# A change to a kernel

A Trainium2 kernel in raw Bass. Each change is traced through the code before it is run; then its result is given, and at the end why.

## The inputs

From the reference program:

~~~python
kernel_name = 'mk_flamingo_gated_d4_seqx_r8_9c19eb'
~~~

The reference program's inputs, by name, type and shape:

~~~text
x: float32 [8, 128, 128]
ctx_1024: float32 [8, 77, 128]
fside_Bx16xSxS2_0: float32 [8, 16, 128, 77]
fside_SxS2_0: float32 [128, 77]
mask_BxS2_bf0: bool [8, 77]
mask_BxS2_bk1: bool [8, 77]
g_xattn: float32 [4]
g_ffn: float32 [4]
L0_xattn_Wq: float32 [128, 128]
L0_xattn_bq: float32 [128]
L0_xattn_Wk: float32 [128, 128]
L0_xattn_bk: float32 [128]
L0_xattn_Wv: float32 [128, 128]
L0_xattn_bv: float32 [128]
L0_xattn_Wo: float32 [128, 128]
L0_xattn_bo: float32 [128]
L0_ffn_router_w: float32 [128, 7]
L0_ffn_routing_bias: float32 [7]
L0_ffn_shared_gate: float32 [128, 352]
L0_ffn_shared_up: float32 [128, 352]
L0_ffn_shared_down: float32 [352, 128]
L0_ffn_routed_gate: float32 [7, 128, 352]
L0_ffn_routed_up: float32 [7, 128, 352]
L0_ffn_routed_down: float32 [7, 352, 128]
L1_xattn_Wq: float32 [128, 128]
L1_xattn_bq: float32 [128]
L1_xattn_Wk: float32 [128, 128]
L1_xattn_bk: float32 [128]
L1_xattn_Wv: float32 [128, 128]
L1_xattn_bv: float32 [128]
L1_xattn_Wo: float32 [128, 128]
L1_xattn_bo: float32 [128]
L1_ffn_router_w: float32 [128, 8]
L1_ffn_up_w: float32 [7, 128, 512]
L1_ffn_gate_w: float32 [7, 128, 512]
L1_ffn_down_w: float32 [7, 512, 128]
L1_ffn_shared_up_w: float32 [128, 512]
L1_ffn_shared_gate_w: float32 [128, 512]
L1_ffn_shared_down_w: float32 [512, 128]
L2_xattn_ln_gamma: float32 [128]
L2_xattn_ln_beta: float32 [128]
L2_xattn_w_q: float32 [128, 1024]
L2_xattn_w_kv: float32 [128, 2048]
L2_xattn_w_out: float32 [1024, 128]
L2_xattn_b_out: float32 [128]
L2_xattn_gate: float32 [1]
L2_ffn_router_w: float32 [8, 128]
L2_ffn_gate_w: float32 [8, 128, 256]
L2_ffn_gate_b: float32 [8, 256]
L2_ffn_up_w: float32 [8, 128, 256]
L2_ffn_up_b: float32 [8, 256]
L2_ffn_down_w: float32 [8, 256, 128]
L2_ffn_down_b: float32 [8, 128]
L3_xattn_Wq: float32 [128, 512]
L3_xattn_Wkv: float32 [128, 1024]
L3_xattn_Wo: float32 [512, 128]
L3_xattn_ln_x_g: float32 [128]
L3_xattn_ln_x_b: float32 [128]
L3_xattn_ln_l_g: float32 [128]
L3_xattn_ln_l_b: float32 [128]
L3_xattn_ln_o_g: float32 [128]
L3_xattn_ln_o_b: float32 [128]
L3_ffn_W_router: float32 [128, 8]
L3_ffn_b_router: float32 [8]
L3_ffn_W1: float32 [8, 128, 512]
L3_ffn_b1: float32 [8, 512]
L3_ffn_W2: float32 [8, 512, 128]
L3_ffn_b2: float32 [8, 128]
~~~

## The kernel

This version passes the check below. Parts that the changes do not touch are left out, as marked.

~~~python
from contextlib import ExitStack
import concourse.bass as bass
from concourse import mybir
F32 = mybir.dt.float32
BF16 = mybir.dt.bfloat16
F32R = mybir.dt.float32r
U8 = mybir.dt.uint8
ACT = mybir.ActivationFunctionType
ALU = mybir.AluOpType
AX = mybir.AxisListType
B, S, D, SK = 8, 128, 128, 77
SP = SK + 1
T = B * S
HALF = T // 2
E = 8
# ... lines 16 to 24 left out
(BQ0, BK0, BV0, BO0, BQ1, BK1, BV1, BO1, G2, B2, BO2, XG3, XB3, LG3, LB3, OG3, OB3) = range(17)
# ... lines 26 to 31 left out
GX, GF, GATE2, RB0, RB3 = 0, 4, 8, 9, 17
NROW = 25
# ... lines 34 to 51 left out
def build(nc, a, out):
    ctx = ExitStack()
    with ctx:
        def sb(name, shape, dt=F32):
            return ctx.enter_context(nc.sbuf_tensor(name, shape, dt))
# ... lines 57 to 59 left out
        xn = sb("xn", [D, T])
# ... lines 61 to 66 left out
        tg = sb("tg", [128, NROW])
# ... lines 68 to 75 left out
        rw = sb("rw", [D, 4, E])
# ... lines 77 to 89 left out
        sel = sb("sel", [128, E, 128], BF16)
        identb = sb("identb", [128, 128], BF16)
        with ExitStack() as sparse:
# ... lines 93 to 116 left out
            qb = sb_sparse("qb", [128, T], BF16)
            zq = sb_sparse("zq", [128, T], BF16)
            sd = sb_sparse("sd", [128, T])
# ... lines 120 to 124 left out
            fs = sb_sparse("fs", [96, 4, 64])
            f0 = sb_sparse("f0", [32, 4, 64])
        with ExitStack() as dense:
            def sb_dense(name, shape, dt=F32):
                return dense.enter_context(nc.sbuf_tensor(name, shape, dt))
            k1 = sb_dense("k1", [128, B, SK])
            km1 = sb_dense("km1", [128, B, 4, SP])
            v1b = sb_dense("v1b", [SK, B, 128])
            q1 = sb_dense("q1", [128, T])
            p1 = sb_dense("p1", [128, 2, 16, SP])
            pt1 = sb_dense("pt1", [SK, 4, 512])
            neg1 = sb_dense("neg1", [128, 2, 16], F32R)
            sum1 = sb_dense("sum1", [128, 2, 2, 16])
            bh, bl = (sb_dense(k, [128, B, SP], F32R) for k in ("bh", "bl"))
            o41 = sb_dense("o41", [128, 512])
            wo41 = sb_dense("wo41", [128, 4, 128])
        with ExitStack() as wide:
# ... lines 142 to 144 left out
            qw = sb_wide("qw", [128, 8, T])
# ... lines 146 to 151 left out
            kw3 = kw[:].rearrange("p (c b s) -> p c b s", c=4, s=KEYS[3])
            vw2 = vw[0:SK, :].rearrange("p (b n) -> p b n", b=B)
            vc3 = vw[0:SK, 0:4096].rearrange("p (b n) -> p b n", b=B)
            vl3 = vw[:, 4096:8192].rearrange("p (b n) -> p b n", b=B)
        Wh, Wl = ([sb(f"{k}{p}", [128, 1536], F32R) for p in range(2)] for k in ("Wh", "Wl"))
        hh, hl = (sb(k, [128, 4, HALF], F32R) for k in ("hh", "hl"))
        xh, xl = (sb(k, [D, T], F32R) for k in ("xh", "xl"))
        gs = sb("gs", [128, 2, HALF])
        cbs = sb("cbs", [128, 2, HALF])
        tt = sb("tt", [128, 2, HALF])
        hb = sb("hb", [128, 4, HALF])
        rt = sb("rt", [128, 12, B, E])
        rc = sb("rc", [128, 6, B])
        ps = ctx.enter_context(nc.psum_tensor("ps", [128, 8, 512], F32))
# ... lines 166 to 179 left out
        xh_s, xl_s = sem("xh_s"), sem("xl_s")
        wh_s = sem("wh_s")
        wl_s, wd_s = sem("wl_s"), sem("wd_s")
        hh_s, hl_s = sem("hh_s"), sem("hl_s")
        wf_s = sem("wf_s")
        x_rdy = sem("x_rdy")
        c_ps, sq_s, var_ps, ln_s, rs_s, xn_s, aff_s = (sem(n) for n in ("c_ps", "sq_s", "var_ps", "ln_s", "rs_s", "xn_s", "aff_s"))
        un_ps, ua_s, uv_s = sem("un_ps"), sem("ua_s"), sem("uv_s")
        s_ps, tm_s, lw_s, e_s, sw_s, rc_s, p_s = (sem(n) for n in ("s_ps", "tm_s", "lw_s", "e_s", "sw_s", "rc_s", "p_s"))
        pt_ps, pt_s, vf_ps, va_s, vv_s, pv_ps, ot_s, out_ps, y_s = (sem(n) for n in (
# ... lines 190 to 210 left out
        f1_ps, mx_s, m1_ps, e1_s, su_s, sum_s, pn_s = (sem(n) for n in ("f1_ps", "mx_s", "m1_ps", "e1_s", "su_s", "sum_s", "pn_s"))
# ... lines 212 to 219 left out
        LN = []
# ... lines 221 to 224 left out
        def context():
            for i in range(2):
                LN.append((cxf[:, i * CXH:(i + 1) * CXH], cxnf[:, i * CXH:(i + 1) * CXH], CXH, XG3, XB3))
        def ln_pair(src, dst, g=None, b=None):
            at = len(LN)
            for i in range(2):
                LN.append((src[:, i * HALF:(i + 1) * HALF], dst[:, i * HALF:(i + 1) * HALF], HALF, g, b))
            return at
        LN_A, LN_F, LN_Y, TWICE = [], [], None, set()
        for l in range(4):
            LN_A.append(ln_pair(x, xn, *{2: (G2, B2), 3: (LG3, LB3)}.get(l, ())))
            if l >= 2:
# ... lines 237 to 246 stand in the diff
            if LN[u][3] is None:
                eng.wait_ge(xn_s, u + 1)
            else:
                eng.wait_ge(aff_s, AFF[u + 1])
# ... lines 251 to 279 left out
        def _(sp):
# ... lines 281 to 301 left out
            for h in range(2):
                sp.wait_ge(x_rdy, 15 + h)
                sp.dma_start(out[:, h * HALF:(h + 1) * HALF], x[:, h * HALF:(h + 1) * HALF]).then_inc(out_s, 16)
            sp.wait_ge(out_s, 32)
        @block.tensor
        def _(pe):
            def layernorm_centers(u0, ready=lambda i: None):
                for u in (u0, u0 + 1):
                    src, _, n, _, _ = LN[u]
                    ready(u - u0)
                    pe.matmul(ps[:, ln_banks(u)[0], 0:n], center, src, start=True, stop=True).then_inc(c_ps, 1)
            def center_unit(u):
                src, _, n, _, _ = LN[u]
                pe.matmul(ps[:, ln_banks(u)[0], 0:n], center, src, start=True, stop=True).then_inc(c_ps, 1)
            def spread_unit(u):
                n = LN[u][2]
                pe.wait_ge(sq_s, u + 1)
                pe.matmul(ps[:, ln_banks(u)[1], 0:n], mean, sq[:, u % 2, 0:n], start=True, stop=True).then_inc(var_ps, 1)
            def layernorm_spreads(u0):
                for u in (u0, u0 + 1):
                    n = LN[u][2]
                    pe.wait_ge(sq_s, u + 1)
                    pe.matmul(ps[:, ln_banks(u)[1], 0:n], mean, sq[:, u % 2, 0:n], start=True, stop=True).then_inc(var_ps, 1)
# ... lines 325 to 330 stand in the diff
                elif r == 1:
# ... lines 332 to 370 left out
            def scores(l, b):
# ... lines 372 to 375 left out
                pe.wait_ge(lw_s, n)
# ... lines 377 to 416 left out
            def weigh(l, b):
# ... lines 418 to 421 left out
                for h in range(HEADS[l]):
                    a, c = h % 2, h // 2
                    if l == 2:
                        if h % 4 == 0:
                            pe.wait_ge(pt_s, 4 * n + h // 4 + 1)
                        if h == 0:
                            pe.wait_ge(y_s, 2 * B + 1 + n)
# ... lines 429 to 454 left out
            def attention_wide(l):
                pe.wait_ge(ld_wa[l], 16)
                context_unit(l, 0)
                layernorm_centers(LN_A[l], lambda i: pe.wait_ge(x_rdy, 4 * l - 1 + i))
# ... lines 459 to 471 left out
                for b in range(B):
# ... lines 473 to 476 left out
                    if b:
# ... lines 478 to 488 stand in the diff
                pe.wait_ge(ld_wa[0], 16)
# ... lines 490 to 503 left out
            def sparse_queries():
                for h in range(2):
                    ln_done(pe, LN_A[0] + h)
                    pe.wait_ge(kall_s, h + 1)
                    pe.matmul(ps[:, 6 + h, :], wa[0][:, 0:128], xn[:, h * HALF:h * HALF + HALF], start=True, stop=True).then_inc(qall_ps, 1)
# ... lines 509 to 515 left out
            def spreads_of_scores():
# ... lines 517 to 522 left out
                for h in range(2):
                    pe.wait_ge(zq_s, h + 1)
                    pe.matmul(ps[:, 6 + h, :], same[:], zq[:, h * HALF:h * HALF + HALF], start=True, stop=True).then_inc(r2_ps, 1)
# ... lines 526 to 675 left out
            def dense_queries():
                for h in range(2):
                    ln_done(pe, LN_A[1] + h)
                    pe.wait_ge(k1_s, h + 1)
                    pe.matmul(ps[:, 6 + h, :], wa[1][:, 0:128], xn[:, h * HALF:h * HALF + HALF], start=True, stop=True).then_inc(q1_ps, 1)
            def dense_scores(b, h):
# ... lines 682 to 684 left out
                if b:
                    pe.wait_ge(e1_s, 2 * b - 1 + h)
# ... lines 687 to 720 left out
            def dense_project(b):
                pe.wait_ge(o41_s, b + 1)
                pe.wait_ge(wo1_s, 1)
                pe.wait_ge(y_s, 1 + B + b)
# ... lines 725 to 727 left out
            def attention_dense():
# ... lines 729 to 734 left out
                for b in range(1, B + 1):
                    if b < B:
                        dense_scores(b, 0)
                    dense_turn(b - 1, 0)
                    dense_turn(b - 1, 1)
# ... lines 740 to 752 stand in the diff
                    pe.wait_ge(ld_wa[0], 16)
                    attention_sparse()
# ... lines 755 to 757 left out
                    return
                attention_wide(l)
# ... lines 760 to 766 stand in the diff
                def spread(j, b):
                    pe.wait_ge(cbs_s, 4 * j + (2 * E * l + b + 1))
                    j, b = (j + b // 4, b % 4) if isinstance(j, int) else (j, b)
                    e = 2 * j + b // 2
                    w = sel[:, e, :] if isinstance(e, int) else sel[:, bass.ds(e, 1), :].rearrange("p a n -> p (a n)")
                    pe.matmul(ps[:, 6 + b % 2, :], w, cT3[:, b % 2 * HALF:b % 2 * HALF + HALF], start=True, stop=True).then_inc(cb_ps, 1)
                def gate_up(j, k):
                    p, h, c = place(k)
                    if k % (2 * n) == 0:
                        pe.wait_ge(wl_s, 2 * j + (E * l + k // (2 * n) + 1))
                    if k == n and isinstance(j, int) and j == 0:
                        pe.wait_ge(xl_s, 2 * l + 2)
                    pe.wait_ge(h_s, j * NU + (U0[l] + k + 1))
                    hs = slice(h * HALF, h * HALF + HALF)
                    for q in range(2 if GATED[l] else 1):
                        ws = slice(q * up + c * 128, q * up + c * 128 + 128)
                        o = ps[:, 2 * q + k % 2, :]
                        pe.matmul(o, Wh[p][:, ws], xh[:, hs], start=True, stop=False)
                        pe.matmul(o, Wh[p][:, ws], xl[:, hs], start=False, stop=False)
                        m = pe.matmul(o, Wl[p][:, ws], xh[:, hs], start=False, stop=True)
                    m.then_inc(gu_ps, 1)
# ... lines 788 to 805 left out
                def step(j, i, last=False):
# ... lines 807 to 809 left out
                    if k < NU or not last:
                        gate_up(j, k)
                    if i < NU or not last:
# ... lines 813 to 825 stand in the diff
                c3b = ps[:, 5, :].bitcast(BF16)
                for t in range(B):
                    m = pe.transpose(c3b[0:32, t * 128:t * 128 + 128], c3[:, t, :], identb[:])
# ... lines 829 to 840 left out
            for l in range(4):
# ... lines 842 to 845 left out
                elif l == 1:
# ... lines 847 to 856 stand in the diff
            def layernorm_squares(u0):
                for u in (u0, u0 + 1):
                    n = LN[u][2]
                    act.wait_ge(c_ps, u + 1)
                    act.activation(sq[:, u % 2, 0:n], ps[:, ln_banks(u)[0], 0:n], ACT.Square).then_inc(sq_s, 1)
            def layernorm(u0):
                layernorm_squares(u0)
                layernorm_rest(u0)
            def square_unit(u):
                n = LN[u][2]
                act.wait_ge(c_ps, u + 1)
                act.activation(sq[:, u % 2, 0:n], ps[:, ln_banks(u)[0], 0:n], ACT.Square).then_inc(sq_s, 1)
            def root_unit(u):
                n = LN[u][2]
                act.wait_ge(var_ps, u + 1)
                scale, bias = (1.0 + EPS, eps2) if u in TWICE else (1.0, eps)
                act.activation(lnv[:, u % 2, 0:n], ps[:, ln_banks(u)[1], 0:n], ACT.Ln, scale=scale, bias=bias[:, 0:1]).then_inc(ln_s, 1)
                act.wait_ge(ln_s, u + 1)
                act.activation(rstd[:, u % 2, 0:n], lnv[:, u % 2, 0:n], ACT.Exp, scale=-0.5).then_inc(rs_s, 1)
# ... lines 876 to 878 left out
            def context_unit(l, r):
# ... lines 880 to 892 left out
                act.activation(dst, src, ACT.Copy).then_inc(ua_s, 1)
            def token_unit(l, h, k):
                act.wait_ge(un_ps, UNIT0[l] + SHADOW[l] + 4 * h + k + 1)
                if l == 3 and k < 2:
                    dst = kw3[:, 2 * k:2 * k + 2, 4 * h:4 * h + 4, SK:SK + S]
                    act.activation(dst, ps[:, 6:8, :].rearrange("p i (b s) -> p i b s", s=S), ACT.Copy).then_inc(ua_s, 1)
                else:
                    c = 2 * k if l == 2 else 2 * (k - 2)
                    act.activation(qw[:, c:c + 2, h * HALF:h * HALF + HALF], ps[:, 6:8, :], ACT.Copy, scale=QSCALE[l]).then_inc(ua_s, 1)
            def gap_unit(l):
                act.wait_ge(un_ps, UNIT0[l] + GAP[l] + 1)
                if l == 2:
                    act.activation(vw2[:, 2, :], ps[0:SK, 6:8, :], ACT.Copy).then_inc(ua_s, 1)
                else:
                    act.activation(vl3[:, 0:2, :], ps[:, 6:8, :], ACT.Copy).then_inc(ua_s, 1)
            def late_values(l, b):
                act.wait_ge(vf_ps, LATE0[l] + LATE[l] * b + 1)
                if l == 2:
                    act.activation(vw2[:, b + AHEAD[l], 0:512], ps[0:SK, 7, :], ACT.Copy).then_inc(va_s, 1)
                else:
                    act.activation(vl3[:, b + AHEAD[l], :], ps[:, 6, :], ACT.Copy).then_inc(va_s, 1)
            def exps(l, b):
                n, W_ = B * (l - 2) + b, HEADS[l] * KEYS[l]
                act.wait_ge(lw_s, n + 1)
                act.activation(pw[:, b % 3, 0:W_], pw[:, b % 3, 0:W_], ACT.Exp).then_inc(e_s, 1)
            def turned(l, b, k):
                n, rows = B * (l - 2) + b, (S if l == 3 and k % 2 else SK)
                act.wait_ge(pt_ps, 4 * n + k + 1)
                act.wait_ge(pv_ps, parts_of(l, b))
                act.activation(pt[0:rows, k * 512:k * 512 + 512], ps[0:rows, 4 + k % 2, :], ACT.Copy).then_inc(pt_s, 1)
            def projected(l, b):
                act.wait_ge(out_ps, B * (l - 2) + b + 1)
                if l < 3:
# ... lines 926 to 931 stand in the diff
                layernorm_rest(LN_A[l])
# ... lines 933 to 941 left out
                for b in range(B):
                    turned(l, b, 0)
                    turned(l, b, 1)
                    if b:
# ... lines 946 to 957 stand in the diff
                for h in range(2):
# ... lines 959 to 961 left out
            def sparse_guess(h):
                act.wait_ge(r2_s, h + 1)
                half = sd[:, h * HALF:h * HALF + HALF]
                act.activation(half, half, ACT.Ln, scale=8 ** -0.5 / SK, bias=tiny[:, 0:1]).then_inc(gl_s, 1)
                act.wait_ge(gl_s, h + 1)
                act.activation(half, half, ACT.Exp, scale=0.5).then_inc(ge_s, 1)
                act.wait_ge(ge_s, h + 1)
                act.activation(half, half, ACT.Identity, bias=shift[:, 0:1]).then_inc(gd_s, 1)
            def sparse_queries():
                act.wait_ge(kt_ps, 1)
                act.activation(kt[:, 0:4, :], ps[0:SK, 2, :], ACT.Copy).then_inc(kta_s, 1)
                for h in range(2):
                    act.wait_ge(qall_ps, h + 1)
                    act.activation(qall[:, h * HALF:h * HALF + HALF], ps[:, 6 + h, :], ACT.Identity, bias=v1(BQ0)).then_inc(qall_s, 1)
                    act.activation(qb[:, h * HALF:h * HALF + HALF], ps[:, 6 + h, :], ACT.Identity, bias=v1(BQ0)).then_inc(qb_s, 1)
                sparse_guess(0)
                for h in range(2):
                    act.wait_ge(vall_ps, h + 1)
                    act.activation(vall[:, 4 * h:4 * h + 4, :], ps[0:SK, 4 + h, :], ACT.Copy).then_inc(vall_s, 1)
# ... lines 981 to 1007 left out
            def sparse_projected(b):
                act.wait_ge(op_ps, b + 1)
                act.activation(y[:, b * S:b * S + S], ps[:, 7, 0:128], ACT.Identity, bias=v1(BO0)).then_inc(y_s, 1)
# ... lines 1011 to 1047 left out
            def dense_inputs():
# ... lines 1049 to 1053 left out
                act.activation(bh[:], bias1[:], ACT.Copy).then_inc(bh_s, 1)
            def dense_queries():
                for h in range(2):
                    act.wait_ge(q1_ps, h + 1)
                    act.activation(q1[:, h * HALF:h * HALF + HALF], ps[:, 6 + h, :], ACT.Identity, bias=v1(BQ1)).then_inc(q1_s, 1)
            def dense_exp(b, h):
# ... lines 1060 to 1062 left out
                act.activation(p1[:, b % 2, 8 * h:8 * h + 8, :].rearrange("p (u h) s -> p u (h s)", u=2), ps[:, 2 * h:2 * h + 2, 0:4 * SP],
                               ACT.Exp).then_inc(e1_s, 1)
            def dense_turned(b, g):
# ... lines 1066 to 1068 left out
                act.activation(pt1[:, g, :], ps[0:SK, 4, :], ACT.Copy).then_inc(ta1_s, 1)
# ... lines 1070 to 1074 left out
            def dense_projected(b):
                act.wait_ge(op1_ps, b + 1)
                act.activation(y[:, b * S:b * S + S], ps[:, 7, 0:128], ACT.Identity, bias=v1(BO1)).then_inc(y_s, 1)
            def attention_dense():
# ... lines 1079 to 1081 left out
                for b in range(1, B + 1):
                    if b >= 2:
                        dense_weighed(b - 2)
# ... lines 1085 to 1096 stand in the diff
                    attention_sparse()
                    return
                if l == 1:
                    attention_dense()
                    return
# ... lines 1102 to 1111 stand in the diff
                    act.preload_act_table(ACT.Silu)
                NU = 4 * n
# ... lines 1114 to 1136 left out
                def high(j, i):
# ... lines 1138 to 1142 left out
                    act.activation(hh[:, i % 4, :], hb[:, i % 4, :], ACT.Copy).then_inc(hh_s, 1)
                def shares(j, b):
                    act.wait_ge(cb_ps, 4 * j + (2 * E * l + b + 1))
                    act.wait_ge(t_sum, 4 * j + (2 * E * l + b + 1))
                    act.activation(cbs[:, b % 2, :], ps[:, 6 + b % 2, :], ACT.Copy).then_inc(cbs_s, 1)
# ... lines 1148 to 1163 left out
            act.activation(tg[:], row[:], ACT.Tanh).then_inc(tanh_s, 1)
            act.wait_ge(init_v, 8)
            for l in range(4):
# ... lines 1167 to 1171 left out
                elif l == 1:
                    layernorm_squares(LN_A[1])
# ... lines 1174 to 1183 stand in the diff
            g.sem_inc(dn_ps, 4)
            g.sem_inc(h_s, 2)
# ... lines 1186 to 1189 left out
            g.sem_inc(y_s, 1)
            def wide_shares(l, b):
# ... lines 1192 to 1194 left out
                g.tensor_tensor(P, P, col[:, b % 3, 2, 0:h].unsqueeze(2).to_broadcast([128, h, nk]), ALU.mult).then_inc(p_s, 1)
# ... lines 1196 to 1211 left out
            def sparse_guess(b):
# ... lines 1213 to 1216 left out
                g.tensor_tensor(gm[:, b % 4, :, :], sd[:, b * S:b * S + S].unsqueeze(1).to_broadcast([128, 4, 128]),
                                pick1.unsqueeze(2).to_broadcast([128, 4, 128]), ALU.mult).then_inc(gm_s, 1)
            def tables():
                g.wait_ge(ld_t, 16 * len(TABLES))
                g.memset(bias1[:, :, SK:SP], NEG)
                g.tensor_scalar(bias1[:, :, 0:SK], pad[:], NEG, None, ALU.mult).then_inc(tab_s, 1)
                g.wait_ge(tab_s, 1)
                g.tensor_tensor(bias1[:, :, 0:SK], bias1[:, :, 0:SK], fside[:].unsqueeze(1).to_broadcast([128, B, SK]), ALU.add).then_inc(tab_s, 1)
                g.tensor_scalar(mrow[:], keep[0:1], -1.0, MASKED, ALU.add, ALU.mult).then_inc(tab_s, 1)
            def sparse_queries(b):
# ... lines 1227 to 1230 left out
                g.tensor_tensor(qm[:, b % 4, :, :], qall[:, b * S:b * S + S].unsqueeze(1).to_broadcast([128, 4, 128]),
                                picks.unsqueeze(2).to_broadcast([128, 4, 128]), ALU.mult).then_inc(qm_s, 1)
            def dense_keys():
                for b in range(B):
# ... lines 1235 to 1237 left out
                    g.tensor_tensor(km1[:, b, :, 0:SK], k1[:, b, :].unsqueeze(1).to_broadcast([128, 4, SK]),
                                    picks.unsqueeze(2).to_broadcast([128, 4, SK]), ALU.mult).then_inc(km1_s, 1)
                    if b == 0:
                        g.wait_ge(ld_wa[1], 16)
                        g.tensor_tensor(wo41[:], wa[1][:, 384:512].unsqueeze(1).to_broadcast([128, 4, 128]),
                                        pick1.unsqueeze(2).to_broadcast([128, 4, 128]), ALU.mult).then_inc(wo1_s, 1)
            def dense_shares(b, h):
# ... lines 1245 to 1247 left out
                g.tensor_tensor(P, P, sum1[:, b % 2, 1, heads].unsqueeze(2).to_broadcast([128, 8, SP]), ALU.mult).then_inc(pn_s, 1)
            def split_weights(l, p, j):
# ... lines 1250 to 1252 left out
                for k, (c0, c1, done) in enumerate(((0, up, wl_s), (up, up + n * 128, wd_s))):
# ... lines 1254 to 1267 left out
                    g.tensor_tensor(l_, w_, h_.bitcast(F32), ALU.subtract).then_inc(done, 1)
                    if not isinstance(j, int):
                        gather(l, j * 4 + (2 * p + k - 4), k)
            def gather(l, b, h):
                g.wait_ge(t_sum, b + (2 * E * l + 3))
# ... lines 1273 to 1279 stand in the diff
                    for p in range(2):
                        split_weights(l, p, j)
# ... lines 1282 to 1288 left out
            g.tensor_tensor(wo4[:], wa[0][:, 384:512].unsqueeze(1).to_broadcast([128, 4, 128]),
                            pick1.unsqueeze(2).to_broadcast([128, 4, 128]), ALU.mult).then_inc(wo4_s, 1)
# ... lines 1291 to 1315 left out
        def _(v):
# ... lines 1317 to 1337 left out
            def ln_unit(u):
                _, dst, n, g, b = LN[u]
                v.wait_ge(rs_s, u + 1)
                v.tensor_tensor(dst, ps[:, ln_banks(u)[0], 0:n], rstd[:, u % 2, 0:n], ALU.mult).then_inc(xn_s, 1)
# ... lines 1342 to 1347 stand in the diff
            def context_unit(l, r):
# ... lines 1349 to 1362 left out
            def token_unit(l, h, k):
                v.wait_ge(un_ps, UNIT0[l] + SHADOW[l] + 4 * h + k + 1)
                if l == 3 and k < 2:
                    dst = kw3[:, 2 * k:2 * k + 2, 4 * h:4 * h + 4, SK:SK + S]
                    v.tensor_copy(dst, ps[:, 4:6, :].rearrange("p i (b s) -> p i b s", s=S)).then_inc(uv_s, 1)
                else:
                    c = 2 * k if l == 2 else 2 * (k - 2)
                    v.tensor_scalar(qw[:, c:c + 2, h * HALF:h * HALF + HALF], ps[:, 4:6, :], QSCALE[l], None, ALU.mult).then_inc(uv_s, 1)
            def wide_lower(l, b):
# ... lines 1372 to 1381 left out
                v.tensor_tensor(P4, S4, top.unsqueeze(3).to_broadcast(view), ALU.subtract).then_inc(lw_s, 1)
            def wide_sums(l, b):
# ... lines 1384 to 1387 left out
                v.tensor_reduce(col[:, b % 3, 1, 0:h], pw[:, b % 3, 0:h * nk].rearrange("p (h s) -> p h s", s=nk), AX.X, ALU.add).then_inc(sw_s, 1)
# ... lines 1389 to 1399 left out
            def attention_wide(l):
                context_unit(l, 1)
                layernorm(LN_A[l])
# ... lines 1403 to 1411 left out
                for b in range(B):
                    if b + 1 < B:
                        wide_sums(l, b + 1)
                    if b + 2 < B:
# ... lines 1416 to 1422 stand in the diff
                v.wait_ge(kv_s, 1)
                v.tensor_scalar(ksum[:], ksum[:], -1.0 / SK, None, ALU.mult).then_inc(kv_s, 1)
                v.wait_ge(kv_s, 2)
                v.tensor_tensor(kc[:], kall[:], ksum[:].unsqueeze(2).to_broadcast([128, B, SK]), ALU.add).then_inc(kc_s, 1)
            def same_heads():
                v.tensor_scalar(same[:].rearrange("p (h d) -> p h d", d=8), hmask.unsqueeze(2).to_broadcast([128, 16, 8]), 0.0, None, ALU.is_gt)
            def sparse_guess():
                v.wait_ge(kt_ps, 2)
                v.tensor_copy(kt[:, 4:8, :], ps[0:SK, 3, :]).then_inc(ktv_s, 1)
                for h in range(2):
                    v.wait_ge(cc_ps, h + 1)
                    v.tensor_tensor(cm[:, 4 * h:4 * h + 4, :].rearrange("p b (h d) -> p b h d", d=8), ps[:, h, :].rearrange("p (b h d) -> p b h d", b=4, d=8),
                                    hmask.unsqueeze(1).unsqueeze(3).to_broadcast([128, 4, 16, 8]), ALU.mult).then_inc(cm_s, 1)
                for h in range(2):
                    hs = slice(h * HALF, h * HALF + HALF)
                    v.wait_ge(cq_ps, h + 1)
                    v.wait_ge(qall_s, h + 1)
                    v.tensor_tensor(zq[:, hs], ps[:, 2 + h, :], qall[:, hs], ALU.mult).then_inc(zq_s, 1)
                    v.wait_ge(r2_ps, h + 1)
                    v.tensor_scalar(sd[:, hs], ps[:, 6 + h, :], 0.0, None, ALU.max).then_inc(r2_s, 1)
# ... lines 1443 to 1458 left out
            def step_down(b, u, e):
                v.wait_ge(sum_ps[u], EVALS * b + e + 1)
                v.wait_ge(rcp_s[u], EVALS * b + e + 1)
                v.scalar_tensor_tensor(out=dlt[:, u, :], in0=rcp[:, u, :], scalar=MOST[e], in1=ps[:, 4 + u, 0:256], op0=ALU.min, op1=ALU.mult).then_inc(dlt_s[u], 1)
# ... lines 1463 to 1543 left out
            def dense_inputs():
# ... lines 1545 to 1548 left out
                v.tensor_tensor(bl[:], bias1[:], bh[:].bitcast(F32), ALU.subtract).then_inc(bl_s, 1)
# ... lines 1550 to 1556 left out
            def dense_sums(b, h):
                v.wait_ge(e1_s, 2 * b + h + 1)
# ... lines 1559 to 1561 left out
                v.tensor_reduce(sum1[:, b % 2, 0, heads], p1[:, b % 2, heads, :], AX.X, ALU.add).then_inc(su_s, 1)
# ... lines 1563 to 1569 left out
            def attention_dense():
# ... lines 1571 to 1574 left out
                for b in range(1, B + 1):
# ... lines 1576 to 1579 left out
                        dense_top(b, 1)
                    dense_turned(b - 1, 3)
# ... lines 1582 to 1587 stand in the diff
                    return
                if l == 1:
# ... lines 1590 to 1592 left out
            def route(l, between):
# ... lines 1594 to 1604 left out
                def first(values, m, oh):
                    step(v.tensor_tensor(oh, values, spread(m), ALU.is_equal))
                    step(v.tensor_tensor(oh, oh, rv, ALU.mult))
                    step(v.reduce_max(s2, oh, AX.X))
                    step(v.tensor_tensor(oh, rv, spread(s2), ALU.is_equal))
                v.wait_ge(lg_ps, l + 1)
                logits = ps[:, 7, 0:B * E].rearrange("p (t e) -> p t e", e=E)
                if l in (0, 3):
                    rb = row[:, (RB0 if l == 0 else RB3):][:, 0:E].unsqueeze(1).to_broadcast([128, B, E])
                    step(v.tensor_tensor(rt[:, 0], logits, rb, ALU.add))
                    if l == 0:
# ... lines 1616 to 1618 left out
                        step(v.tensor_scalar(w1, X, 1.0, None, ALU.add))
# ... lines 1620 to 1622 left out
                else:
                    step(v.tensor_copy(val, logits))
                top(val, m1)
                if l:
                    step(v.tensor_tensor(L, val, spread(m1), ALU.subtract))
# ... lines 1628 to 1656 left out
                step(v.tensor_reduce(s1, w1, AX.X, ALU.add))
                if l == 2:
                    step(v.tensor_scalar(s1, s1, 1e-9, None, ALU.add))
# ... lines 1660 to 1662 left out
                step(v.tensor_tensor(res[:, :, 0:n], w1, spread(r1), ALU.mult))
                parts(l, step)
            def parts(l, step):
                c, r1, r2 = rt[:, 9], rt[:, 10], rt[:, 11]
                step(v.tensor_scalar(c, c, tg[:, GF + l:GF + l + 1], None, ALU.mult))
                step(v.tensor_copy(c3[:, :, 0:E], c))
                step(v.tensor_tensor(r1, c, c3[:, :, 0:E], ALU.subtract))
                step(v.tensor_copy(c3[:, :, E:2 * E], r1))
                step(v.tensor_tensor(r2, r1, c3[:, :, E:2 * E], ALU.subtract))
                step(v.tensor_copy(c3[:, :, 2 * E:3 * E], r2))
                v.sem_inc(c3_s, 1)
                step.end()
# ... lines 1675 to 1684 stand in the diff
                    if i >= NU:
                        j, i = j + 1, i - NU
# ... lines 1687 to 1691 left out
                    if l == 2:
# ... lines 1693 to 1696 left out
                        v.scalar_tensor_tensor(out=hb[:, i % 4, :], in0=up, scalar=ub, in1=gs[:, i % 2, :],
                                               op0=ALU.add, op1=ALU.mult).then_inc(h_s, 1)
                    else:
                        v.tensor_tensor(hb[:, i % 4, :], up, gs[:, i % 2, :], ALU.mult).then_inc(h_s, 1)
                def low(j, i):
# ... lines 1702 to 1713 left out
                    v.tensor_tensor(hl[:, i % 4, :], hb[:, i % 4, :], hh[:, i % 4, :].bitcast(F32), ALU.subtract).then_inc(hl_s, 1)
                def combine(j, b):
# ... lines 1716 to 1719 left out
                    if l < 2:
                        v.tensor_tensor(tt[:, h, :], ps[:, 4 + h, :], cbs[:, h, :], ALU.mult).then_inc(t_sum, 1)
                    else:
# ... lines 1723 to 1726 left out
                        v.scalar_tensor_tensor(out=tt[:, h, :], in0=ps[:, 4 + h, :], scalar=db, in1=cbs[:, h, :],
                                               op0=ALU.add, op1=ALU.mult).then_inc(t_sum, 1)
                def update(h):
                    v.wait_ge(t_sum, 2 * E * l + 2 * E + h + 1)
                    v.wait_ge(pa_s, 2 * (E - 1) * (l + 1) + h + 1)
                    xs = x[:, h * HALF:h * HALF + HALF]
                    v.tensor_tensor(xs, xs, tt[:, h, :], ALU.add).then_inc(x_rdy, 1)
                def step(j, i, last=False):
# ... lines 1735 to 1739 left out
                    if i >= 2 and (i - n - 1) % n == 0 and b >= 0:
                        combine(j, b)
                        if last and b >= 2:
# ... lines 1743 to 1753 stand in the diff
                v.tensor_copy(cT3[0:32, :], ps[0:32, 5, :].bitcast(BF16)).then_inc(ct_s, 1)
                with v.Fori(0, E // 2 - 1) as j:
                    for i in range(2, NU + 2):
# ... lines 1757 to 1770 stand in the diff
            v.memset(eps[:], EPS).then_inc(init_v, 1)
            v.memset(eps2[:], EPS ** 2).then_inc(init_v, 1)
# ... lines 1773 to 1780 left out
            v.tensor_tensor(tg[:, GX + 2:GX + 3], tg[:, GX + 2:GX + 3], tg[:, GATE2:GATE2 + 1], ALU.mult).then_inc(tg_s, 1)
            v.wait_ge(tg_s, 1)
            for l in range(4):
# ... lines 1784 to 1786 left out
                    dense_inputs()
                if l < 2:
# ... lines 1789 to 1799 stand in the diff
    import concourse.bacc as bacc
    from concourse.bass_utils import run_bass_kernel_spmd as run
# ... lines 1802 to 1808 left out
    const[:, CENTER:CENTER + 128] = np.eye(128) - 1.0 / D
    const[:, MEAN:MEAN + 128] = 1.0 / D
# ... lines 1811 to 1817 left out
    sel = np.zeros((128, E, 128), ml_dtypes.bfloat16)
    for e in range(E):
        sel[[e, E + e, 2 * E + e], e] = 1
    identb = np.eye(128).astype(ml_dtypes.bfloat16)
# ... lines 1822 to 1828 left out
    rw = np.stack([np.concatenate([i["L0_ffn_router_w"], np.zeros((D, 1), f)], 1), i["L1_ffn_router_w"], i["L2_ffn_router_w"].T,
# ... lines 1830 to 1871 left out
~~~

## The check

Each version is built for the chip and then run in the instruction-level simulator with its race detector on. The run must end, and the outputs must be finite and agree with the reference within bounds. A version can fail by a data race, a semaphore race, a deadlock, NaN or inf, wrong values, a read of memory that it has not written, or a refusal by the build. The simulator fills memory that was never written with NaN and refuses most reads of bytes that still belong to an earlier tile. The race detector takes semaphore waits and drains, with what follows from them, as order. Queue order serves between TensorE's matmuls and transposes, except in the row-tile case below; on another engine it does not order a compute instruction's write after an earlier compute instruction's read, whatever the distance. It also counts as data races, when nothing orders them, two engines on one PSUM bank and 32-partition quadrant, reads included; two matmuls from different row tiles of one tiling mode into one bank and quadrant; and two Pool instructions in which different Q7 cores both read or both write the same 16 partitions, the cores being counted from each operand's start partition. A wait on an engine's compute instruction covers its earlier compute instructions. Most reads of SBUF or PSUM bytes last written under another tensor's name are refused, padding included.

## Change 1, to the kernel above

~~~diff
--- before.py
+++ after.py
@@ -237,10 +237,17 @@
                 TWICE |= {LN_A[l], LN_A[l] + 1}
             if l == 0:
                 context()
-            if l == 3:
-                LN_Y = ln_pair(y, y, OG3, OB3)
-            LN_F.append(ln_pair(x, xn))
+            if l < 3:
+                LN_F.append(ln_pair(x, xn))
+        LN_Y = len(LN)
+        LN_F.append(LN_Y + 1)
+        for h in range(2):
+            half = slice(h * HALF, h * HALF + HALF)
+            LN.append((y[:, half], y[:, half], HALF, OG3, OB3))
+            LN.append((x[:, half], xn[:, half], HALF, None, None))
         AFF = [sum(1 for u in LN[:i] if u[3] is not None) for i in range(len(LN) + 1)]
+        def f_unit(l, h):
+            return LN_F[l] + (2 * h if l == 3 else h)
         def ln_banks(u):
             return (u % 2, 2 + u % 2)
         def ln_done(eng, u):
@@ -325,6 +332,9 @@
             def layernorm(u0, ready=lambda i: None):
                 layernorm_centers(u0, ready)
                 layernorm_spreads(u0)
+            def stay_warm(n):
+                for i in range(n):
+                    pe.matmul(ps[:, 4, 0:256], identb[:], sel[:, 0:2, :].rearrange("p a n -> p (a n)"), start=True, stop=True)
             def unit_free(l, r):
                 if r == 0:
                     pe.wait_ge(cbs_s, 2 * E * l + 2)
@@ -478,11 +488,27 @@
                         project(l, b - 1)
                     if l == 2 and late(l, b):
                         late_values(l, b, 0)
+                    if b == B - 2:
+                        pe.wait_ge(lw_s, B * (l - 1))
+                        if l == 3:
+                            pe.wait_ge(y_s, B * 3 + B // 2 + 1)
+                            center_unit(LN_Y)
+                        else:
+                            pe.wait_ge(x_rdy, 4 * l + 1)
+                            center_unit(f_unit(l, 0))
+                    if b == B - 1 and l == 3:
+                        pe.wait_ge(x_rdy, 4 * l + 1)
+                        center_unit(f_unit(l, 0))
                     turn(l, b, 2)
                     turn(l, b, 3)
+                    if b == B - 2:
+                        spread_unit(LN_Y if l == 3 else f_unit(l, 0))
+                    if b == B - 1 and l == 3:
+                        spread_unit(f_unit(l, 0))
                     if late(l, b):
                         late_values(l, b, LATE[l] - 1)
                     weigh(l, b)
+                stay_warm(7)
                 project(l, B - 1)
             def sparse_inputs():
                 pe.wait_ge(ld_cx, 16)
@@ -740,13 +766,20 @@
                     if b < B:
                         dense_scores(b, 1)
                         dense_lower(b, 0)
+                    else:
+                        pe.wait_ge(e1_s, 2 * B)
+                        pe.wait_ge(x_rdy, 5)
+                        center_unit(f_unit(1, 0))
                     dense_turn(b - 1, 2)
                     dense_turn(b - 1, 3)
                     if b < B:
                         dense_lower(b, 1)
+                    else:
+                        spread_unit(f_unit(1, 0))
                     if b >= 2:
                         dense_project(b - 2)
                     dense_values(b - 1)
+                stay_warm(6)
                 dense_project(B - 1)
             def attention(l):
                 if l == 0:
@@ -760,7 +793,7 @@
             def experts(l):
                 n, H = NC[l], NC[l] * 128
                 up, down = H, (2 * H if GATED[l] else H)
-                ln_done(pe, LN_F[l])
+                ln_done(pe, f_unit(l, 0))
                 NU = 4 * n
                 def place(i):
                     return i // (2 * n) % 2, i // n % 2, i % n
@@ -813,13 +846,31 @@
                         down_(j, i)
                 if l == 0:
                     pe.wait_ge(ld_t, 16 * len(TABLES))
-                for t in range(B):
-                    if t == B // 2:
-                        ln_done(pe, LN_F[l] + 1)
-                    m = pe.matmul(ps[:, 7, t * E:t * E + E], xn[:, t * S:t * S + S], rw[:, l, :], start=True, stop=True)
+                def logits(t):
+                    return pe.matmul(ps[:, 7, t * E:t * E + E], xn[:, t * S:t * S + S], rw[:, l, :], start=True, stop=True)
+                for t in range(B // 2):
+                    logits(t)
+                if l == 3:
+                    pe.wait_ge(y_s, B * 4 + 1)
+                    center_unit(LN_Y + 2)
+                    stay_warm(4)
+                    spread_unit(LN_Y + 2)
+                    stay_warm(18)
+                if l:
+                    pe.wait_ge(x_rdy, 4 * l + 2)
+                    center_unit(f_unit(l, 1))
+                    stay_warm(4)
+                    spread_unit(f_unit(l, 1))
+                    pe.wait_ge(xl_s, 2 * l + 1)
+                    gate_up(0, 0)
+                    stay_warm(4)
+                ln_done(pe, f_unit(l, 1))
+                for t in range(B // 2, B):
+                    m = logits(t)
                 m.then_inc(lg_ps, 1)
-                pe.wait_ge(xl_s, 2 * l + 1)
-                for k in range(3):
+                if l == 0:
+                    pe.wait_ge(xl_s, 1)
+                for k in range(1 if l else 0, 3):
                     gate_up(0, k)
                 step(0, 0)
                 pe.wait_ge(c3_s, l + 1)
@@ -847,10 +898,6 @@
                     dense_inputs()
                     layernorm_spreads(LN_A[1])
                 attention(l)
-                if l == 3:
-                    layernorm(LN_Y, lambda i: pe.wait_ge(y_s, B * 3 + (i + 1) * B // 2 + 1))
-                if l:
-                    layernorm(LN_F[l], lambda i: pe.wait_ge(x_rdy, 4 * l + 1 + i))
                 experts(l)
         @block.scalar
         def _(act):
@@ -926,6 +973,10 @@
                     act.activation(y[:, b * S:b * S + S], ps[:, 6, 0:128], ACT.Identity, bias=v1(BO2)).then_inc(y_s, 1)
                 else:
                     act.activation(y[:, b * S:b * S + S], ps[:, 6, 0:128], ACT.Copy).then_inc(y_s, 1)
+            def high_x(l, h):
+                hs = slice(h * HALF, h * HALF + HALF)
+                ln_done(act, f_unit(l, h))
+                act.activation(xh[:, hs], xn[:, hs], ACT.Copy).then_inc(xh_s, 1)
             def attention_wide(l):
                 layernorm_squares(LN_A[l])
                 context_unit(l, 0)
@@ -946,12 +997,22 @@
                         projected(l, b - 1)
                     if l == 2 and late(l, b):
                         late_values(l, b)
+                    unit = None
+                    if b == B - 2:
+                        unit = LN_Y if l == 3 else f_unit(l, 0)
+                    if b == B - 1 and l == 3:
+                        unit = f_unit(l, 0)
+                    if unit is not None:
+                        square_unit(unit)
                     turned(l, b, 2)
                     turned(l, b, 3)
+                    if unit is not None:
+                        root_unit(unit)
                     if l == 3 and late(l, b):
                         late_values(l, b)
                     if b + 2 < B:
                         exps(l, b + 2)
+                high_x(l, 0)
                 projected(l, B - 1)
             def sparse_inputs():
                 act.wait_ge(ld_vec, 16)
@@ -1085,12 +1146,17 @@
                     dense_turned(b - 1, 0)
                     if b < B:
                         dense_exp(b, 0)
+                    else:
+                        square_unit(f_unit(1, 0))
                     dense_turned(b - 1, 2)
                     if b < B:
                         dense_exp(b, 1)
+                    else:
+                        root_unit(f_unit(1, 0))
                     if b >= 2:
                         dense_projected(b - 2)
                 dense_weighed(B - 1)
+                high_x(1, 0)
                 dense_projected(B - 1)
             def attention(l):
                 if l == 0:
@@ -1102,10 +1168,8 @@
                 attention_wide(l)
             def experts(l):
                 n = NC[l]
-                for h in range(2):
-                    hs = slice(h * HALF, h * HALF + HALF)
-                    ln_done(act, LN_F[l] + h)
-                    act.activation(xh[:, hs], xn[:, hs], ACT.Copy).then_inc(xh_s, 1)
+                for h in range(1 if l else 0, 2):
+                    high_x(l, h)
                 act.wait_ge(rx_in, l + 1)
                 act.activation(rt[:, 1], rt[:, 0], ACT.Exp, scale=-1.0 if l == 0 else 1.0).then_inc(rx_s, 1)
                 if l < 3:
@@ -1174,10 +1238,9 @@
                     dense_inputs()
                     layernorm_rest(LN_A[1])
                 attention(l)
-                if l == 3:
-                    layernorm(LN_Y)
-                if l:
-                    layernorm(LN_F[l])
+                for u in {0: (), 3: (LN_Y + 2, f_unit(3, 1))}.get(l, (f_unit(l, 1),)):
+                    square_unit(u)
+                    root_unit(u)
                 experts(l)
         @block.gpsimd
         def _(g):
@@ -1273,7 +1336,7 @@
                 xs = x[:, h * HALF:h * HALF + HALF]
                 g.tensor_tensor(xs, xs, tt[:, h, :], ALU.add).then_inc(pa_s, 1)
             def split_layer(l):
-                g.wait_ge(y_s, B * (l + 1) + 1)
+                g.wait_ge(y_s, B * l + 2)
                 for p in range(2):
                     split_weights(l, p, 0)
                 with g.Fori(1, E // 2) as j:
@@ -1342,6 +1405,18 @@
                 if g is not None:
                     v.wait_ge(xn_s, u + 1)
                     v.tensor_scalar(dst, dst, v1(g), v1(b), ALU.mult, ALU.add).then_inc(aff_s, 1)
+            def residual(l, h):
+                if l < 3:
+                    v.wait_ge(y_s, B * l + (h + 1) * B // 2 + 1)
+                else:
+                    ln_done(v, LN_Y + 2 * h)
+                xs, ys = x[:, h * HALF:h * HALF + HALF], y[:, h * HALF:h * HALF + HALF]
+                v.scalar_tensor_tensor(out=xs, in0=ys, scalar=tg[:, GX + l:GX + l + 1], in1=xs,
+                                       op0=ALU.mult, op1=ALU.add).then_inc(x_rdy, 1)
+            def low_x(l, h):
+                hs = slice(h * HALF, h * HALF + HALF)
+                v.wait_ge(xh_s, 2 * l + h + 1)
+                v.tensor_tensor(xl[:, hs], xn[:, hs], xh[:, hs].bitcast(F32), ALU.subtract).then_inc(xl_s, 1)
             def layernorm(u0):
                 ln_unit(u0)
                 ln_unit(u0 + 1)
@@ -1416,7 +1491,15 @@
                         wide_lower(l, b + 2)
                     if l == 2 and late(l, b):
                         late_values(l, b)
+                    if b == B - 1:
+                        ln_unit(f_unit(l, 0))
                     weighed(l, b)
+                    if b == B - 3 and l == 2:
+                        residual(l, 0)
+                    if b == B - 2 and l == 3:
+                        ln_unit(LN_Y)
+                        residual(l, 0)
+                low_x(l, 0)
             def keys_centered():
                 v.wait_ge(kall_s, 2)
                 v.tensor_reduce(ksum[:], kall[:], AX.X, ALU.add).then_inc(kv_s, 1)
@@ -1582,6 +1665,10 @@
                     if b < B:
                         dense_sums(b, 0)
                         dense_sums(b, 1)
+                    if b == B - 1:
+                        residual(1, 0)
+                ln_unit(f_unit(1, 0))
+                low_x(1, 0)
             def attention(l):
                 if l == 0:
                     attention_sparse()
@@ -1675,10 +1762,6 @@
             def experts(l):
                 n = NC[l]
                 NU = 4 * n
-                def low_x(h):
-                    hs = slice(h * HALF, h * HALF + HALF)
-                    v.wait_ge(xh_s, 2 * l + h + 1)
-                    v.tensor_tensor(xl[:, hs], xn[:, hs], xh[:, hs].bitcast(F32), ALU.subtract).then_inc(xl_s, 1)
                 def hidden(j, i):
                     if not GATED[l]:
                         return
@@ -1743,11 +1826,12 @@
                             update(b - 2)
                 def between(k):
                     if k == 0:
-                        low_x(1)
+                        low_x(l, 1)
                         hidden(0, 0)
                     else:
                         step(0, 0)
-                low_x(0)
+                if l == 0:
+                    low_x(0, 0)
                 route(l, between)
                 step(0, 1)
                 v.wait_ge(ct_ps, l + 1)
@@ -1757,14 +1841,6 @@
                         step(j, i)
                 for i in range(2, NU + 2):
                     step(E // 2 - 1, i, True)
-            def residual(l, h):
-                if l < 3:
-                    v.wait_ge(y_s, B * l + (h + 1) * B // 2 + 1)
-                else:
-                    ln_done(v, LN_Y + h)
-                xs, ys = x[:, h * HALF:h * HALF + HALF], y[:, h * HALF:h * HALF + HALF]
-                v.scalar_tensor_tensor(out=xs, in0=ys, scalar=tg[:, GX + l:GX + l + 1], in1=xs,
-                                       op0=ALU.mult, op1=ALU.add).then_inc(x_rdy, 1)
             v.memset(c3[:], 0.0).then_inc(init_v, 1)
             v.memset(cT3[:], 0.0).then_inc(init_v, 1)
             v.memset(onerow[:], 1.0).then_inc(init_v, 1)
@@ -1789,11 +1865,10 @@
                     layernorm(LN_A[l])
                 attention(l)
                 if l:
-                    for h in range(2):
-                        if l == 3:
-                            ln_unit(LN_Y + h)
-                        residual(l, h)
-                    layernorm(LN_F[l])
+                    if l == 3:
+                        ln_unit(LN_Y + 2)
+                    residual(l, 1)
+                    ln_unit(f_unit(l, 1))
                 experts(l)
 def kernel(**inputs):
     import numpy as np
~~~

### Trace

1. Hunks in order.
 - LN table: layer 3 order becomes y0, x0, y1, x1; adds `f_unit`. Touches the unit numbers that set banks u%2 and 2+u%2, and the sq/lnv/rstd slots.
 - PE `stay_warm`: bf16 matmuls into bank 4, columns 0:256.
 - PE wide loop: center and spread for the first half at b=6 (and b=7 for l=3), waits on lw_s, y_s, x_rdy; `stay_warm(7)`.
 - PE dense loop: the same at b=8, waits e1_s 16 and x_rdy 5; `stay_warm(6)`.
 - PE experts: waits on `f_unit(l, 0)`, logits 0..3 into bank 7 first, then the second half's layernorm and an early `gate_up(0, 0)`.
 - PE layer loop: the separate LN_Y and LN_F calls are removed.
 - ACT: `high_x` moved out and called before the last `projected`; square and root units placed in the loops; layer loop changed.
 - Pool: `split_layer` waits y_s ≥ B*l+2 in place of B*(l+1)+1.
 - DVE: `residual` and `low_x` moved, early calls in the wide and dense loops; layer loop changed.

2. Unit numbers. Layer 0 appends 0,1, context 2,3, F 4,5. Layer 1: A 6,7, F 8,9. Layer 2: A 10,11, F 12,13. Layer 3: A 14,15, then LN_Y=16, x0=17, y1=18, x1=19. `LN_F[l] + (2 * h if l == 3 else h)` gives 17 and 19. Does each engine use the units in rising order, as `c_ps, u + 1` demands? PE for l=3: 16 at b=6, 17 at b=7, 18 and 19 in experts. ACT: `unit` 16, 17, then `(LN_Y + 2, f_unit(3, 1))`. DVE: 16 after weighed(6), 17 before weighed(7), then 18, 19. All agree.

3. Can wide layer 2 deadlock at b=6? PE waits lw_s ≥ 8 and x_rdy ≥ 9. DVE issues `wide_lower(l, 7)` in its b=5 trip. `residual(2, 0)` follows weighed(5) and needs y_s ≥ 21, which is batch 3's projection, made in ACT's b=4 trip. None of these needs PE's work after the wait. ACT squares before turned(6,2), and PE's spread needs only sq_s 13, so that chain closes too.

4. Layer 3: PE at b=6 waits y_s ≥ 29 = 1+24+4, and batch 5 is already projected by then. DVE `ln_unit(16)` needs rs_s 17, set by ACT at the end of its b=6 trip, after PE's spread, which stands before weigh(6). At b=7 PE waits x_rdy 13, from `residual(3, 0)` after weighed(6). `ln_unit(17)` stands before weighed(7), while spread(17) stands before weigh(7). No cycle.

5. Are banks 0..3 free when unit 12, 16 or 17 writes there? `pe.wait_ge(lw_s, B * (l - 1))` is 8 or 16: every score tile has been lowered, and the waited DVE instruction covers that engine's earlier reads. In dense, `pe.wait_ge(e1_s, 2 * B)` covers ACT's exp reads of ps banks 0..3. Free on both routes.

6. `stay_warm` writes bank 4. For l=2, weigh(7) waits pt_s up to 4n+4, so turned(7,2), ACT's last bank-4 read, is done. For l=3 the waits are in left-out lines. Operands are bf16, output is 256 fp32 columns in one bank with start=True, all legal. Its calls begin only after layer 0's `ld_t` wait on PE.

7. Dense schedule. DVE at b=7 does `residual(1, 0)`: y_s ≥ 8+4+1 = 13, batch 3 projected. x_rdy becomes 5. PE at b=8 centers unit 8 in bank 0, ACT squares it, PE spreads into bank 2, ACT roots it, DVE `ln_unit(8)` sets xn_s to 9. ACT then runs dense_projected(6), dense_weighed(7), `high_x(1, 0)`, dense_projected(7). Nothing waits backwards.

8. What else lies in bank 7 when the first logits go out in layer 1? The projection is read by `act.activation(y[:, b * S:b * S + S], ps[:, 7, 0:128], ...)` in `dense_projected`, and logits(0) writes `ps[:, 7, 0:8]`, logits(3) `ps[:, 7, 24:32]`. Same bank, all four quadrants, same columns.
 PE order: `dense_project(B - 1)` waits o41_s 8, wo1_s 1 and y_s 16 (batch 6 read out), then writes bank 7. Next is experts(1): `ln_done(pe, f_unit(1, 0))`, that is xn_s ≥ 9, then logits(0) at once.

9. Does xn_s ≥ 9 imply y_s ≥ 17? DVE's ninth xn increment waits rs_s ≥ 9. ACT makes that in its b=8 trip, before `high_x(1, 0)` and before `dense_projected(B - 1)`. In fact `high_x` itself waits xn_s ≥ 9, so the increment always precedes ACT's read for batch 7. It orders nothing after that read.
 Another wait? `if l == 0: pe.wait_ge(ld_t, ...)` does not apply. The first wait that carries batch 7 is `pe.wait_ge(x_rdy, 4 * l + 2)` = 6, from `residual(1, 1)`, which waits y_s 17. It stands after the loop `for t in range(B // 2): logits(t)`. The removed `layernorm(LN_F[l], lambda i: pe.wait_ge(x_rdy, 4 * l + 1 + i))` had put that wait ahead of every logit.
 So PE's write and ACT's read of bank 7 are unordered. ACT waits only op1_ps 8, which the matmul just before the logits raises. The PSUM page of the Trainium skill names TensorE write against ScalarE read in one bank and quadrant as a collision, and the bytes overlap as well.

10. Do layers 2 and 3 have the same fault? Their projection is read from `ps[:, 6, 0:128]`, so bank 7 logits do not meet it. Layer 0 keeps its order: its attention is untouched and its ln_done was already on the first half before.

11. Early `gate_up(0, 0)`: k%2=0 gives banks 0 and 2. Units 9, 13 and 19 lie in 1 and 3. Unit 18 (banks 0, 2) is finished by x_rdy 14, since `residual(3, 1)` follows `ln_unit(18)`. wl_s for the layer is reached because Pool now starts at y_s ≥ B*l+2, the first projection of this layer, by which time the previous layer's weight reads have ended through x_rdy.

12. `high_x(l, 0)` writes xh half 0 and `low_x(l, 0)` writes xl half 0 after the previous layer's experts, ordered through x_rdy into the attention. xl_s counts stay 2l+1 and 2l+2.

13. Weighing: no build refusal or deadlock appears in the printed lines. The fault of step 9 is present on every schedule, because no semaphore chain joins ACT's batch-7 read to PE's layer-1 logits(0). Wrong y values could follow, but the detector should report the access pair first. The forecast is a data race on PSUM bank 7 at the end of layer 1's attention.

Verdict before the run: it fails with a data race (chance of passing: 4 in 100).

### Result

The version failed with a data race.

~~~text
RaceCondition: Single-core race (core 0)
WRITE(Wl0) without proper synchronization with prior op READ(qm) which is PE instruction #642, but this WRITE is only synchronized with PE instructions through #633.
Prior Instruction I-1092 :  PE Matmult wait:S[rv_s0]>=20 out=[dt.float32@ps_set:[[4096, 77], [1, 512]]] in=[dt.float32@qm_set+512:[[2048, 32], [1, 512]], dt.float32@kc_set+385:[[616, 32], [1, 77]]] start_tensor_calc=True stop_tensor_calc=False tile_size=(32, 128) tile_position=(0, 0) 
Current Instruction I-7205 :  PL TensorTensor wait:S[wh_s]>=1 out=[dt.float32r@Wl0_set:[[1536, 128], [1, 768]]] in=[dt.float32@W0_set:[[1536, 128], [1, 768]], dt.float32@Wh0_set:[[1536, 128], [1, 768]]] op=AluOpType.subtract  update:S[wl_s]++1
~~~

## Trying a fix

Pool's subtract I-7205 writes Wl0 while PE #642 (I-1092) still reads qm; Pool is ordered only through #633. Wl0 is allocated after the sparse stack closes and gets qm's bytes. y_s starts at 1, so layer 0's new `g.wait_ge(y_s, B * l + 2)` passes after batch 0's projection; the removed bound, 9, meant all eight. The repair restores that bound: later layers likely reuse their attention bytes too. `high_x(1, 0)` has the same slip, and `high_x(l, 0)` may have it: they release xl writes before the last projection. Back-to-back allocation would put xl on o41 and wo41. Each is moved after the ACT instruction that waits for that projection. Step 9's separate bank-7 race needs PE to wait y_s 17 before layer 1's logits.

~~~diff
--- before.py
+++ after.py
@@ -847,4 +847,6 @@
                 if l == 0:
                     pe.wait_ge(ld_t, 16 * len(TABLES))
+                if l == 1:
+                    pe.wait_ge(y_s, B * 2 + 1)
                 def logits(t):
                     return pe.matmul(ps[:, 7, t * E:t * E + E], xn[:, t * S:t * S + S], rw[:, l, :], start=True, stop=True)
@@ -1013,6 +1015,6 @@
                     if b + 2 < B:
                         exps(l, b + 2)
+                projected(l, B - 1)
                 high_x(l, 0)
-                projected(l, B - 1)
             def sparse_inputs():
                 act.wait_ge(ld_vec, 16)
@@ -1157,6 +1159,6 @@
                         dense_projected(b - 2)
                 dense_weighed(B - 1)
+                dense_projected(B - 1)
                 high_x(1, 0)
-                dense_projected(B - 1)
             def attention(l):
                 if l == 0:
@@ -1337,5 +1339,5 @@
                 g.tensor_tensor(xs, xs, tt[:, h, :], ALU.add).then_inc(pa_s, 1)
             def split_layer(l):
-                g.wait_ge(y_s, B * l + 2)
+                g.wait_ge(y_s, B * (l + 1) + 1)
                 for p in range(2):
                     split_weights(l, p, 0)
~~~

Pool again splits weights only after the layer's last projection, so the qm read is finished. The moved `high_x` calls follow ACT's wait for that projection, and `low_x` follows them through xh_s. PE's wait for y_s 17 follows `dense_project(B - 1)`, which ACT can read out without further PE work, so no cycle appears. Counts stay unchanged. The remaining risk is bank 4 or another early access whose partners are left out. Chance of passing: 70 in 100.

The patched version passed the check.

The patched version passed the check; it was not run on a chip. The run confirms the four edits only together: the Pool wait for layers 1 to 3, the two `high_x` moves and the bank 7 wait were not tested alone. For layers 2 and 3 the first two guess at left-out `wide` lines, so they may add needless order. The early weight split is given up, as is `high_x` ahead of the last readout.

## Why change 1 failed

Storage of a closed allocation scope may be reused, so a write into the later buffer must be ordered after the last reads and writes of the earlier tensor on those bytes. The rule comes from the shared bytes, whatever the names. Before the change, Pool's wait for every projection of the layer supplied that order.

A chip could compute wrong values too. The overview page of the Trainium skill calls unsynchronised access by independent engines a real hazard, and the bytes are shared.

The trace in hindsight. The forecast of a data race was right, but by another cause. Steps 8 and 9 chose PSUM bank 7 in layer 1; the run reported a Pool write in layer 0.

Step 10, "Layer 0 keeps its order", holds for the bank 7 logits but not for the layer as a whole. Step 11 reasons only from "the previous layer's weight reads", which layer 0 lacks, and never compares `Wh` and `Wl` with the closed scopes. Step 12 looks back to the previous layer's experts and omits the current layer's dense tensors, which likely lie under `xh` and `xl`. Step 13's "data race on PSUM bank 7" is not the pair reported.

The bank 7 pair follows from the printed lines but was not run on its own; the patched version orders it with a wait. Step 6 rested on left-out lines for layer 3.

To carry over. When a change lowers a semaphore wait, compute the old and new values for every layer, the first included. Then list which tensors of already closed allocation scopes lie under the buffers written behind that wait, and check that the new value, or another wait, still covers their last reads and writes.
